# A change to a kernel

A Trainium2 kernel in Tile. Each change is traced through the code before it is run; then its result is given, and at the end why.

## The inputs

From the reference program:

~~~python
kernel_name = 'mk_perceiver_d2_seqx_r2_9e5c8c'
~~~

The reference program's inputs, by name, type and shape:

~~~text
x: float32 [8, 64, 512]
ctx_1024: float32 [8, 1601, 512]
mask_BxS2_bf1: bool [8, 1601]
L0_xattn_Wq: float32 [1024, 512]
L0_xattn_Wkv: float32 [2048, 512]
L0_xattn_Wout: float32 [512, 1024]
L0_xattn_b_out: float32 [512]
L0_attn_q_w: float32 [1024, 512]
L0_attn_k_w: float32 [256, 512]
L0_attn_v_w: float32 [256, 512]
L0_attn_o_w: float32 [512, 1024]
L0_attn_dw_r: float32 [512, 1, 7]
L0_attn_pw_r: float32 [512, 512]
L0_attn_dw_i: float32 [512, 1, 7]
L0_attn_pw_i: float32 [512, 512]
L0_attn_gate_w: float32 [512, 512]
L0_attn_alpha_raw: float32 [1]
L0_ffn_W_proj: float32 [512, 512]
L0_ffn_b_proj: float32 [512]
L0_ffn_W_gate: float32 [512, 8]
L0_ffn_W1: float32 [8, 512, 2048]
L0_ffn_b1: float32 [8, 2048]
L0_ffn_ln1_g: float32 [8, 2048]
L0_ffn_ln1_b: float32 [8, 2048]
L0_ffn_W2: float32 [8, 2048, 512]
L0_ffn_b2: float32 [8, 512]
L0_ffn_ln_g: float32 [512]
L0_ffn_ln_b: float32 [512]
L1_xattn_Wq: float32 [512, 512]
L1_xattn_bq: float32 [512]
L1_xattn_Wk: float32 [512, 512]
L1_xattn_bk: float32 [512]
L1_xattn_Wv: float32 [512, 512]
L1_xattn_bv: float32 [512]
L1_xattn_Wp: float32 [512, 512]
L1_xattn_bp: float32 [512]
L1_xattn_q_gamma: float32 [32]
L1_xattn_q_beta: float32 [32]
L1_xattn_k_gamma: float32 [32]
L1_xattn_k_beta: float32 [32]
L1_attn_Wq: float32 [512, 512]
L1_attn_Wk: float32 [512, 512]
L1_attn_Wv: float32 [512, 512]
L1_attn_u: float32 [16, 32]
L1_attn_v: float32 [16, 32]
L1_attn_Wo: float32 [512, 512]
L1_attn_bo: float32 [512]
L1_ffn_w1: float32 [2048, 512]
L1_ffn_b1: float32 [2048]
L1_ffn_w2: float32 [512, 2048]
L1_ffn_b2: float32 [512]
~~~

## The kernel

This version passes the check below. Parts that the changes do not touch are left out, as marked.

~~~python
from contextlib import ExitStack
import numpy as np
import concourse.bass as bass
import concourse.tile as tile
from concourse import mybir
from concourse.bass import ds, ts
from concourse.masks import make_identity
F32 = mybir.dt.float32
BF16 = mybir.dt.bfloat16
U8 = mybir.dt.uint8
U32 = mybir.dt.uint32
AF = mybir.ActivationFunctionType
ALU = mybir.AluOpType
AX = mybir.AxisListType
PSUM = bass.MemoryType.PSUM
DRAM = bass.MemoryType.DRAM
P = 128
B, S, D = 8, 64, 512
NT = B * S // P
DC = D // P
# ... lines 21 to 24 left out
FMAX = float(np.finfo(np.float32).max)
# ... lines 26 to 92 left out
NPAIR = LAST // 2
# ... lines 94 to 101 left out
def l0_xattn(K, x, d, ternary, kept):
    tc, nc = K.tc, K.nc
    with ExitStack() as es:
        wp = es.enter_context(tc.tile_pool(name="a_w", bufs=1))
        cp = es.enter_context(tc.tile_pool(name="a_ctx", bufs=NPAIR))
        dp = es.enter_context(tc.tile_pool(name="a_d", bufs=1, space=DRAM))
# ... lines 108 to 124 left out
        def load_columns(b, half=0):
            pairs = []
            for i in range(NPAIR):
                q = cp.tile([P, 7, QH], F32, tag="pair", name="ctxT")
# ... lines 129 to 138 left out
            if not half:
                for i, q in enumerate(pairs):
                    tc.keep_in_program_order(nc.sync.dma_start(kept[b][:, i], q))
            return pairs
        def load_rows(b):
            pairs = []
            for i in range(NPAIR):
                q = cp.tile([P, 7, QH], F32, tag="pair", name="ctx")
# ... lines 147 to 174 left out
                    ps = ps_m.tile([P, HALF], F32, tag="mm", name="vt_ps")
# ... lines 176 to 181 left out
                ps = ps_m.tile([P, QH], F32, tag="mm", name="vl_ps")
# ... lines 183 to 199 left out
            ps = ps_m.tile([P, HALF], F32, tag="mm", name="kl_ps")
# ... lines 201 to 210 left out
            ps = ps_m.tile([P, NG, B], F32, tag="mm", name="kkT_ps")
# ... lines 212 to 216 left out
            ps = ps_m.tile([P, NG, S], F32, tag="mm", name="row_ps")
# ... lines 218 to 254 left out
                ps = ps_m.tile([P, DC, P], F32, tag="mm", name="xt_ps")
# ... lines 256 to 270 left out
                ps = ps_m.tile([P, HALF], F32, tag="mm", name="q_ps")[:, :REST]
# ... lines 272 to 276 left out
                ps = ps_m.tile([P, HALF], F32, tag="mm", name="row_ps")[:, :REST]
# ... lines 278 to 281 left out
                    pair = [ps_m.tile([P, HALF], F32, tag="mm", name="qk_ps")[:, :REST] for _ in range(2)]
# ... lines 283 to 330 left out
                pair = [(ps_m.tile([P, DC, 2, S], F32, tag="mm", name="qk_ps") if j else bank([P, DC, 2, S], "qk_ps")) for _ in range(2)]
# ... lines 332 to 365 left out
        ps = ps_m.tile([P, B * NK], F32, tag="mm", name="m_ps")
# ... lines 367 to 379 left out
            ternary.scales(ps_m.tile([P, 16], F32, tag="mm", name="w_ps"), ones[:, 0:1])
# ... lines 381 to 470 left out
                ps = ps_m.tile([P, HALF], F32, tag="mm", name="s_ps")
# ... lines 472 to 518 left out
            ps = ps_m.tile([P, 4, P], F32, tag="mm", name="m_ps")
# ... lines 520 to 523 left out
            ps = ps_m.tile([P, HALF], F32, tag="mm", name="top_ps")
# ... lines 525 to 527 left out
        def softmax(s, top, tail):
            parts = []
            nc.vector.tensor_sub(tail[:TAIL], tail[:TAIL], top[:TAIL])
            nc.scalar.activation(tail[:TAIL], tail[:TAIL], AF.Exp)
            for k in range(0, LAST, 2):
                n = 2
                nc.vector.tensor_sub(s[:, k : k + n], s[:, k : k + n], top.unsqueeze(1).to_broadcast([P, n, HALF]))
                nc.scalar.activation(s[:, k : k + n], s[:, k : k + n], AF.Exp)
# ... lines 536 to 605 left out
            sums = ps_m.tile([P, NG // 2, S], F32, tag="mm", name="sum_ps")
# ... lines 607 to 610 left out
            ps = ps_m.tile([P, NG // 2, S], F32, tag="mm", name="v_ps")
# ... lines 612 to 627 left out
        def load_out():
            weights = []
            for k in range(0, NG, 3):
                w = cp.tile([P, 7, QH], F32, tag="pair", name="wo")[:, :6, :]
# ... lines 632 to 638 left out
            ps = ps_m.tile([P, D], F32, tag="mm", name="o_ps")
# ... lines 640 to 646 left out
        before = mixed = projection = None
# ... lines 648 to 678 left out
                finish()
                project()
                mixed = step - 1, attend(b0, half0, before, load_rows(b0))
            if step < 2 * B:
                before = softmax(s, top, tail)
            if step == 0:
                values_of_tails(left)
                keys_of_left(left, qT1)
            if step == 3:
                some(5 * NG)
                aside = of_weights()
        finish()
        project()
        for _ in aside:
            pass
NLOW = 4
NHIGH = 29
KS = 7
PADL = NHIGH + KS - 1
def fourier_constants():
    n = np.arange(S)
    f = np.arange(S // 2 + 1)
    ang = 2 * np.pi * ((f[:, None] * n[None, :]) % S) / S
    fwd = np.stack([np.cos(ang), -np.sin(ang)])
    w = np.where((f == 0) | (f == S // 2), 1.0, 2.0)[:, None] / S
    inv = np.stack([w * np.cos(ang), -w * np.sin(ang)])
    inv[1, 0] = inv[1, S // 2] = 0.0
    conv = np.zeros((2, S, 2, 2, PADL))
    ihigh = np.zeros((2, 2, 64, 2, S))
    mix = np.zeros((2, S, 2, S))
    spread = np.zeros((NT, 2, NT, 64))
    for b in range(2):
        at = slice(b * NHIGH, (b + 1) * NHIGH)
        for part in range(2):
            conv[b, :, part, b, KS - 1 :] = fwd[part, NLOW:].T
            ihigh[:, part, at, b, :] = inv[part, NLOW:]
            mix[b, :, b, :] += fwd[part, NLOW:].T @ inv[part, NLOW:]
        for t in range(NT):
            spread[t, b, t, at] = 1.0
    low = np.zeros((B, S, B, 2, NLOW))
    ilow = np.zeros((B, 2, NLOW, B, S))
    for b in range(B):
        for part in range(2):
            low[b, :, b, part] = fwd[part, :NLOW].T
            ilow[b, part, :, b] = inv[part, :NLOW]
    group = np.arange(64) // NLOW
    apart = np.where(group[:, None] == group[None, :], 0.0, -FMAX)
    f32 = {
        "c_conv": conv.reshape(P, 4 * PADL),
        "c_mix": mix.reshape(P, P),
        "c_ihigh": ihigh.transpose(0, 2, 1, 3, 4).reshape(P, 2 * P),
        "c_spread": spread.reshape(B, NT * 64),
        "c_low": low.reshape(NT, P, 64),
        "c_ilow": np.tile(ilow.reshape(64, B * S), (2, 1)),
        "c_twice": np.tile(np.eye(64), (2, 1)),
        "c_apart": np.concatenate([apart, apart]),
    }
    return {k: v.astype(np.float32) for k, v in f32.items()}
def l0_attn(K, x, d, after_loads, fold):
    tc, nc = K.tc, K.nc
    with ExitStack() as es:
        cp = es.enter_context(tc.tile_pool(name="b_c", bufs=1, side="right", reuse_waits="tile"))
        xp = es.enter_context(tc.tile_pool(name="b_x", bufs=1, side="right", reuse_waits="tile"))
        stp = es.enter_context(tc.tile_pool(name="b_st", bufs=2, side="right", reuse_waits="tile"))
        wp = es.enter_context(tc.tile_pool(name="b_w", bufs=1, reuse_waits="tile"))
        bp = es.enter_context(tc.tile_pool(name="b_b", bufs=1, reuse_waits="tile"))
        rp = es.enter_context(tc.tile_pool(name="b_r", bufs=2, reuse_waits="tile"))
        pm = es.enter_context(tc.tile_pool(name="b_ps", bufs=4, space=PSUM))
        ph = es.enter_context(tc.tile_pool(name="b_psh", bufs=4, space=PSUM))
        def weight(pool, name, shape, src):
            t = pool.tile(shape, F32, tag=name, name=name)
            nc.sync.dma_start(t, src)
            return t
        def const(name):
            a = d[name]
            return weight(cp, name, list(a.shape), a)
        def chunked(name):
            a = d[name]
            return weight(wp, name, [P, DC, a.shape[1]], a.rearrange("(c p) n -> p c n", p=P))
        low = weight(cp, "c_low", [P, NT, 64], d["c_low"].rearrange("t p n -> p t n"))
        conv, twice = const("c_conv"), const("c_twice")
        dw = weight(cp, "L0a_dw", [P, DC, 2, KS], d["L0a_dw"])
        qw, kw, vw = chunked("L0a_qwT"), chunked("L0a_kwT"), chunked("L0a_vwT")
        apart, spread = const("c_apart"), const("c_spread")
        gw = chunked("L0a_gwT")
        alpha = cp.tile([P, 2], F32, tag="alpha", name="alpha")
        raw = cp.tile([P, 1], F32, tag="alpha_raw", name="alpha_raw")
        nc.sync.dma_start(raw, d["L0a_alpha"].unsqueeze(0).partition_broadcast(P))
        ow = weight(wp, "L0a_ow", [P, 4, 2, D], d["L0a_ow"].rearrange("c h p n -> p c h n"))
        pw = [chunked("L0a_pwrT"), chunked("L0a_pwiT")]
        mix, ilow = const("c_mix"), const("c_ilow")
        ihigh = weight(cp, "c_ihigh", [P, 2, P], d["c_ihigh"].rearrange("p (r n) -> p r n", r=2))
        xn = xp.tile([P, NT, D], F32, tag="xn", name="xn")
        K.layernorm(stp, x, xn)
        def half(i):
            return ds(64 * (i % 2), 64)
        after_loads(bp)
        xl = bp.tile([P, D], F32, tag="xl", name="xl")
        ps = pm.tile([P, D], F32, tag="mm", name="xl_ps")
        for t in range(NT):
            nc.tensor.matmul(ps[half(t)], lhsT=low[:, t, :], rhs=xn[:, t, :], start=t < 2, stop=t >= 2)
        nc.vector.tensor_copy(xl, ps)
        wide = [P, DC * 2 * NT * 2 * PADL]
        xc = bp.tile(wide, F32, tag="xc", name="xc").rearrange(
            "p (c r t b l) -> p c r t b l", c=DC, r=2, t=NT, b=2
        )
        def channels(c):
            for t in range(NT):
                ps = pm.tile([P, 2, 2, 2, PADL], F32, tag="mm", name="xc_ps")
                for i in range(2):
                    nc.tensor.matmul(
                        ps[:, i].rearrange("p r b l -> p (r b l)"),
                        lhsT=xn[:, t, ts(c + i, P)],
                        rhs=conv,
                        start=True,
                        stop=True,
                    )
                for i in range(2):
                    K.copy(xc[:, c + i, :, t], ps[:, i])
        channels(0)
        xlT = bp.tile([P, DC, 64], F32, tag="xlT", name="xlT")
        ps = pm.tile([P, DC, 64], F32, tag="mm", name="xlT_ps")
# ... lines 801 to 808 stand in the diff
        ps = pm.tile([P, D], F32, tag="mm", name="q_ps")
        for c in range(DC):
            for h in range(2):
                nc.tensor.matmul(
                    ps[half(h)], lhsT=xlT[:, c, :], rhs=qw[:, c, ts(h, D)], start=c == 0, stop=c == DC - 1
                )
        nc.scalar.mul(q, ps, 64**-0.5)
        channels(2)
        ps = pm.tile([P, 4, 2, 64], F32, tag="mm", name="qT_ps")
        for g in range(4):
            nc.tensor.transpose(ps[:, g].rearrange("p a n -> p (a n)"), q[:, ts(g, P)], K.ident)
        for h in range(2):
            r = half(h)
            nc.scalar.copy(
                qb[r, :, r].rearrange("p (a g) n -> p a g n", a=2), ps[r].rearrange("p g a n -> p a g n")
            )
        v = bp.tile([64, 256], F32, tag="v", name="v")
        k = bp.tile([P, 4, 2, 64], F32, tag="k", name="k")[64:]
        ps = pm.tile([P, 256], F32, tag="mm", name="kv_ps")
        for c in range(DC):
            for h, w in enumerate((vw, kw)):
                nc.tensor.matmul(ps[half(h)], lhsT=xlT[:, c, :], rhs=w[:, c, :], start=c == 0, stop=c == DC - 1)
        nc.vector.tensor_copy(
            k, ps[64:].rearrange("p (g n) -> p g n", n=64).unsqueeze(2).to_broadcast([64, 4, 2, 64])
        )
        nc.scalar.copy(v, ps[:64])
        kT = bp.tile([P, 4, 64], F32, tag="kT", name="kT")
        ps = pm.tile([P, 4, 64], F32, tag="mm", name="kT_ps")
        for g in range(4):
            nc.tensor.transpose(ps[:, g, :], k[:, g].rearrange("p a n -> p (a n)"), K.ident[64:, 64:])
        nc.vector.tensor_copy(kT, ps)
        s = bp.tile([P, NG, 64], F32, tag="s", name="s")
        ps = pm.tile([P, NG, 64], F32, tag="mm", name="s_ps")
        for g in range(NG):
            nc.tensor.matmul(ps[:, g, :], lhsT=qb[:, g, :], rhs=kT[:, g // 2, :], start=True, stop=True)
# ... lines 844 to 857 stand in the diff
        nc.vector.tensor_scalar_mul(fused, xl, alpha[:, 1:2])
        p = pairs_attend(
            K, bp, pm, s, rs, [v[:, ds(64 * (g // 2), 64)] for g in range(NG)], 64, shared=True
        )
        pT = bp.tile([P, 4, P], F32, tag="pT", name="pT")
        ps = pm.tile([P, 4, P], F32, tag="mm", name="pT_ps")
        for i in range(4):
            nc.tensor.transpose(ps[:, i, :], p[:, ts(i, 2), :].rearrange("p g e -> p (g e)"), K.ident)
        nc.vector.tensor_copy(pT, ps)
        ps = pm.tile([P, D], F32, tag="mm", name="a_ps")
        for n in range(8):
            nc.tensor.matmul(
                ps[half(n)],
                lhsT=pT[:, n // 2, half(n)],
                rhs=ow[:, n // 2, n % 2, :],
                start=n < 2,
                stop=n >= 6,
            )
        nc.vector.scalar_tensor_tensor(fused, ps, alpha[:, 0:1], fused, ALU.mult, ALU.add)
        fold(pm, "mm")
        z = bp.tile([P, DC, 2, NT, 64], F32, tag="z", name="z")
        nc.gpsimd.memset(z.rearrange("p c r t n -> p (c r t) n")[:, :, 2 * NHIGH :], 0.0)
        hs = [[ph.tile([P, D], F32, tag="h", name="h_ps") for _ in range(2)] for _ in range(2)]
        for c in range(DC):
            for part in range(2):
                y = rp.tile([P, B, NHIGH], F32, tag="y", name="y", bufs=4)
                src = xc[:, c, part].rearrange("p t b l -> p (t b) l")
                for j in range(KS):
                    w = dw[:, c, part, j : j + 1]
                    if j == 0:
                        nc.scalar.mul(y, src[:, :, ds(j, NHIGH)], w)
                    else:
                        nc.vector.scalar_tensor_tensor(y, src[:, :, ds(j, NHIGH)], w, y, ALU.mult, ALU.add)
                nc.scalar.activation(
                    z[:, c, part, :, : 2 * NHIGH], y.rearrange("p (t b) l -> p t (b l)", b=2), AF.Gelu
                )
                for u in range(2):
                    nc.tensor.matmul(
                        hs[u][part],
                        lhsT=z[:, c, part, ts(u, 2), :].rearrange("p t n -> p (t n)"),
                        rhs=pw[part][:, c, :],
                        start=c == 0,
                        stop=c == DC - 1,
                    )
        a = bp.tile(wide, F32, tag="xc", name="a")[:, : 4 * D].rearrange("p (u r n) -> p u r n", u=2, r=2)
        for u in range(2):
            gate = rp.tile([P, D], F32, tag="gate", name="gate")
            ps = pm.tile([P, D], F32, tag="mm", name="gate_ps")
            nc.tensor.matmul(ps, lhsT=spread[:, ts(u, P)], rhs=gates, start=True, stop=True)
            nc.scalar.copy(gate, ps)
            for part in range(2):
                nc.vector.tensor_mul(a[:, u, part, :], hs[u][part], gate)
            ys = [pm.tile([P, D], F32, tag="mm", name="y_ps") for _ in range(2)]
            for i in range(2):
                nc.tensor.matmul(ys[i], lhsT=ilow[:, ts(2 * u + i, P)], rhs=fused, start=True, stop=False)
            for i in range(2):
                nc.tensor.matmul(ys[i], lhsT=mix, rhs=xn[:, 2 * u + i, :], start=False, stop=False)
            for part in range(2):
                for i in range(2):
                    r = ds(64 * i, 64)
                    nc.tensor.matmul(
                        ys[i], lhsT=ihigh[r, part, :], rhs=a[r, u, part, :], start=False, stop=part == 1
                    )
            for i in range(2):
                nc.vector.tensor_add(x[:, 2 * u + i, :], x[:, 2 * u + i, :], ys[i])
def softmax_rows(K, pool, s):
    nc = K.nc
    shape = list(s.shape)
    m = pool.tile([P, NG], F32, tag="sm_m", name="sm_m")
# ... lines 927 to 933 stand in the diff
def pairs_attend(K, pool, psum, s, rs, vs, e, shared):
    nc = K.nc
    pT = pool.tile([64, NG, P], F32, tag="pa_pT", name="pa_pT")
    for g in range(0, NG, 4):
        ps = psum.tile([P, 4, P], F32, tag="mm", name="pa_t")
        for i in range(4):
            nc.tensor.transpose(ps[:64, i, :], s[:, g + i, :], K.ident)
        K.copy(pT[:, ds(g, 4), :], ps[:64])
    o = pool.tile([P, NG, e], F32, tag="pa_o", name="pa_o")
    ps = psum.tile([P, NG, 64], F32, tag="mm", name="pa_ps")
    for g in range(NG):
        nc.tensor.matmul(ps[:, g, :], lhsT=pT[:, g, :], rhs=vs[g], start=True, stop=True)
    own_heads(K, o, ps, rs, e, shared)
    return o
def own_heads(K, o, ps, rs, e, shared=False):
    if shared:
        K.nc.vector.tensor_mul(o, ps, rs.unsqueeze(2).to_broadcast([P, NG, e]))
        return
    for h in range(2):
        r = ds(64 * h, 64)
        K.nc.vector.tensor_mul(
            o[r], ps[r, :, ds(e * h, e)], rs[r].unsqueeze(2).to_broadcast([64, NG, e])
        )
E_ = 8
HID = 2048
CAP = 128
def routing_constants():
    i = np.arange(P)
    return {
        "c_before": (i[:, None] < i[None, :]).astype(np.float32),
        "c_slot": np.broadcast_to(i.astype(np.float32), (P, P)),
        "c_order": np.broadcast_to((E_ - np.arange(E_)).astype(np.float32), (P, NT, E_)),
    }
class Experts:
    MORE = 2
    def __init__(self, K, pool, d):
        self.K, self.pool, self.d = K, pool, d
        self.more = None
        self.held = {}
    def load_projection(self, gate):
        nc, d = self.K.nc, self.d
        self.wg, self.folded, self.bias = gate
        nc.sync.dma_start(self.wg, d["L0f_gate"].rearrange("(c p) n -> p c n", p=P))
        self.turned, self.wpj = (self.pool.tile([P, DC, 512], F32, tag="w2", name=n) for n in ("wpT", "wpj"))
        for t, name in (self.turned, "L0f_WpT"), (self.wpj, "L0f_Wp"):
            nc.sync.dma_start(t, d[name].rearrange("(c p) n -> p c n", p=P))
    def fold(self, psum, tag):
        nc = self.K.nc
        ps = psum.tile([P, 512], F32, tag=tag, name="gate_ps")
        for i in range(DC):
            for c in range(DC):
                nc.tensor.matmul(
                    ps[:, ts(i, E_)], lhsT=self.turned[:, c, ts(i, P)], rhs=self.wg[:, c, :E_],
                    start=c == 0, stop=c == DC - 1,
                )
        for c in range(DC):
            nc.tensor.matmul(
                ps[:E_, 64:65], lhsT=self.wg[:, c, :E_], rhs=self.wg[:, c, E_:], start=c == 0, stop=c == DC - 1
            )
        nc.vector.tensor_copy(self.folded.rearrange("p c e -> p (c e)"), ps[:, : DC * E_])
        nc.vector.tensor_scalar_mul(self.bias, self.K.ident[:E_, :E_], ps[:E_, 64:65])
    def place(self, i, tag):
        pool = self.pool if self.more is None or i % (4 + self.MORE) < 4 else self.more
        return pool.tile([P, DC, 512], F32, tag=tag, name=tag)
    def load(self, e):
        if e >= E_:
            return
        nc, d = self.K.nc, self.d
        w1, w2 = [], []
        for n in range(4):
            t = self.place(4 * e + n, "w1")
            nc.sync.dma_start(t, d["L0f_W1"][e, :, ts(n, 512)].rearrange("(c p) n -> p c n", p=P))
            w1.append(t)
        for n in range(4):
            t = self.pool.tile([P, DC, 512], F32, tag="w2", name="w2")
            nc.sync.dma_start(t, d["L0f_W2"][e, ts(n, 512), :].rearrange("(c p) n -> p c n", p=P))
            w2.append(t)
        self.held[e] = w1, w2
def l0_ffn(K, x, d, experts, slots, done, ahead):
    tc, nc = K.tc, K.nc
    with ExitStack() as es:
        wp = es.enter_context(tc.tile_pool(name="c_w", bufs=1, reuse_waits="tile"))
        bp = es.enter_context(tc.tile_pool(name="c_b", bufs=1, reuse_waits="tile"))
        lp = es.enter_context(tc.tile_pool(name="c_l", bufs=2, reuse_waits="tile"))
        experts.more = es.enter_context(tc.tile_pool(name="c_m", bufs=experts.MORE, reuse_waits="tile"))
        ph = es.enter_context(tc.tile_pool(name="c_psh", bufs=4, space=PSUM, reuse_waits="tile"))
        pt = es.enter_context(tc.tile_pool(name="c_pst", bufs=2, space=PSUM, reuse_waits="tile"))
        pm = es.enter_context(tc.tile_pool(name="c_psm", bufs=2, space=PSUM, reuse_waits="tile"))
# ... lines 1022 to 1026 left out
        before = weight("c_before", [P, P], d["c_before"])
# ... lines 1028 to 1035 left out
        xf = bp.tile([P, NT, D], F32, tag="xf", name="xf")
        key = bp.tile([P, NT], F32, tag="key", name="key")
        index = bp.tile([P, NT], U32, tag="index", name="index")
        op = es.enter_context(tc.tile_pool(name="c_o", bufs=1, reuse_waits="tile"))
        chosen = [op.tile([P, NT, P], F32, tag=f"chosen{e}", name="chosen") for e in range(2)]
        with tc.tile_pool(name="c_q", bufs=1, reuse_waits="tile") as qp:
# ... lines 1042 to 1058 left out
            one = qp.tile([P, NT, E_], F32, tag="one", name="one")
# ... lines 1060 to 1065 left out
            earlier = qp.tile([P, NT, E_], F32, tag="earlier", name="earlier")
# ... lines 1067 to 1086 left out
            for t in range(NT):
                ps = pm.tile([P, D], F32, tag="mm", name="xf_ps")
# ... lines 1089 to 1102 left out
        def gather(e):
# ... lines 1104 to 1108 left out
            ps = pm.tile([P, DC, CAP], F32, tag="mm", name="tok_ps")
# ... lines 1110 to 1126 left out
        class Hidden:
# ... lines 1128 to 1158 left out
            def out(self):
                ps = pm.tile([P, D], F32, tag="mm", name="oe_ps")
# ... lines 1161 to 1169 left out
        after = gather(1)
# ... lines 1171 to 1192 left out
        o = bp.tile([P, NT, D], F32, tag="xf", name="o")
# ... lines 1194 to 1215 left out
        self.K, self.d, self.pool, self.queries = K, d, keys, queries
# ... lines 1217 to 1238 left out
        self.sums = [self.pool.tile([P, 4 * P], F32, tag=f"sums{i}", name="sums") for i in range(2)]
# ... lines 1240 to 1258 left out
GROUPS = NPAIR // PAIRS
# ... lines 1260 to 1262 left out
        self.before = None
# ... lines 1264 to 1280 left out
        self.before = mul, take, x_, p5
# ... lines 1282 to 1291 left out
        self.before = None
# ... lines 1293 to 1295 left out
def l1_xattn(K, x, d, ahead, queries_done, in_last, kept):
    tc, nc = K.tc, K.nc
    SET = 2 * P
    with ExitStack() as es:
        dp = es.enter_context(tc.tile_pool(name="d_d", bufs=1, space=DRAM))
        ep = es.enter_context(tc.tile_pool(name="d_e", bufs=1, reuse_waits="tile"))
        cp = es.enter_context(tc.tile_pool(name="d_c", bufs=GROUPS, reuse_waits="tile"))
# ... lines 1303 to 1315 left out
        def load(b, g):
            q = cp.tile([P, PAIRS, 7, QH], F32, tag="ctxT", name="ctxT")
# ... lines 1318 to 1334 left out
        ones, minus_half, sums = ahead.ones, ahead.minus_half, ahead.sums
# ... lines 1336 to 1340 left out
        spread = dp.tile([B, P, DC, S], F32, tag="spread", name="spread")
        ps = bank([P, DC], "bk_ps")
        nc.tensor.matmul(ps, lhsT=ahead.across, rhs=bk, start=True, stop=True)
# ... lines 1344 to 1444 left out
        with tc.tile_pool(name="d_q", bufs=1, reuse_waits="tile") as tq, tc.tile_pool(name="d_l", bufs=2, reuse_waits="tile") as lp:
# ... lines 1446 to 1490 left out
            for t in range(NT):
# ... lines 1492 to 1510 left out
                nc.sync.dma_start(spread[ds(2 * t, 2)].rearrange("b p c q -> p c b q"), qs)
# ... lines 1512 to 1517 left out
        def queries_of(b, c):
            for i in range(4):
                r = ds(DH * i, DH)
                nc.sync.dma_start(qb[c][r, i, :], spread[b, r, c, :])
        def scores(c, r, spare=False):
            if spare:
                s = cp.tile([P, PAIRS, 7, QH], F32, tag="ctxT", name="s").rearrange("p u k (h q) -> p (u k) h q", q=S)
# ... lines 1525 to 1557 left out
        def exponentials(s, m=None):
# ... lines 1559 to 1568 left out
            for k0, n in (0, 7), (7, NK - 7):
                part = s[:, ds(k0, n)]
                nc.vector.tensor_sub(part, part, top.to_broadcast([P, n, 2 * P]))
                nc.scalar.activation(part, part, AF.Exp)
# ... lines 1573 to 1579 left out
        def attend(c, s, total, acc, rs):
            for k in range(NK):
                for j in range(2):
# ... lines 1583 to 1589 left out
                    if k == j == 0:
                        tc.keep_in_program_order(product)
# ... lines 1592 to 1699 left out
    of = np.arange(P) // DH % 2
# ... lines 1701 to 1704 left out
class TernaryWeights:
# ... lines 1706 to 1720 left out
    def pass_by(self, piece, i):
        w = piece([D], "wraw").rearrange("p a b -> p (a b)")
        self.tc.keep_in_program_order(self.nc.scalar.dma_start(self.shaped(w, i), self.from_[i]))
# ... lines 1724 to 1726 left out
    def measure(self, w, i):
        self.tc.keep_in_program_order(
# ... lines 1729 to 1738 left out
    def round(self, w, i):
        nc, n = self.nc, i // 8
        q = w.bitcast(BF16)[:, :1024]
        keep = self.tc.keep_in_program_order
# ... lines 1743 to 1754 left out
def rms_levels(K, pool, y, top, mean_square, scale=1.0, eps=None):
# ... lines 1756 to 1767 left out
def l1_tail(K, x, d, w, known):
    tc, nc = K.tc, K.nc
    FIRST = NT - 1
    with ExitStack() as es:
        def early_pool(name):
            return es.enter_context(tc.tile_pool(name=name, bufs=1, reuse_waits="tile"))
# ... lines 1774 to 1777 left out
        dp = es.enter_context(tc.tile_pool(name="e_d", bufs=1, space=DRAM))
        pe = es.enter_context(tc.tile_pool(name="e_pse", bufs=3, space=PSUM))
        pm = es.enter_context(tc.tile_pool(name="e_psm", bufs=3, space=PSUM))
# ... lines 1781 to 1909 left out
        def probabilities(t):
            p = ring("j", "p")
            qu = groups[t // FIRST].qu[:, :, t % FIRST]
            halves = of_pairs(pm, "mm", qu, lambda r, c, b: kT[r, c, ds((2 * t + b) * S, S)], "s_ps")
# ... lines 1914 to 1920 left out
            nc.scalar.activation(rows, rows, AF.Exp)
# ... lines 1922 to 1925 left out
        def turn(p):
            pT = ring("j", "pT").rearrange("p j c b k -> p j c (b k)")
            for j in range(2):
                ps = pm.tile([P, D], F32, tag="mm", name="pT_ps")
# ... lines 1930 to 1933 left out
        def attend(t, pT):
            o = [
                pm.tile([P, D], F32, tag="mm", name="o_ps").rearrange("p (c h q) -> p c h q", c=DC, h=2)
# ... lines 1937 to 1956 left out
        def out(t, oT):
            ps = pm.tile([P, D], F32, tag="mm", name="out_ps")
# ... lines 1959 to 2013 left out
        def layer2(t, h, level):
# ... lines 2015 to 2017 left out
            ps = pm.tile([P, D], F32, tag="mm", name="o2_ps")
# ... lines 2019 to 2025 left out
        keys(first, pm, "mm")
        p = probabilities(0)
        last.turn()
        values(first, pm, "mm")
# ... lines 2030 to 2049 left out
def program(tc, d):
    nc = tc.nc
    with tc.tile_pool(name="const", bufs=1) as cp, tc.tile_pool(name="memory", bufs=1, space=DRAM) as memory:
        K = Ctx(tc, cp)
        x = cp.tile([P, NT, D], F32, tag="x", name="x")
        nc.sync.dma_start(x[:, 0, :], d["x"][:P])
        w = TernaryWeights(K, cp, memory, d)
# ... lines 2057 to 2059 left out
        with tc.tile_pool(name="experts", bufs=4) as ep, tc.tile_pool(name="gate", bufs=1, reuse_waits="tile") as gp:
# ... lines 2061 to 2076 left out
            ahead = Ahead(
                K, d,
                keys.enter_context(tc.tile_pool(name="keys", bufs=1, side="right")),
                queries.enter_context(tc.tile_pool(name="queries", bufs=1, side="right")),
# ... lines 2081 to 2083 left out
        with tc.tile_pool(name="early", bufs=NT - 1) as sp:
# ... lines 2085 to 2175 left out
~~~

## The check

Each version is built for the chip and then run in the instruction-level simulator with its race detector on. The run must end, and the outputs must be finite and agree with the reference within bounds. A version can fail by a data race, a semaphore race, a deadlock, NaN or inf, wrong values, a read of memory that it has not written, or a refusal by the build. The simulator fills memory that was never written with NaN and refuses most reads of bytes that still belong to an earlier tile. Tile gives a tile its slot at its first write; tiles of one tag take their slots in the order in which the code first writes them, while other ready work may be reordered; a deadlock over slots is found when the kernel is built.

## Change 1, to the kernel above

~~~diff
--- before.py
+++ after.py
@@ -801,8 +801,9 @@
         for c in range(DC):
             nc.tensor.matmul(ps[:, c, :], lhsT=xl[:, ts(c, P)], rhs=twice, start=True, stop=True)
         nc.vector.tensor_copy(xlT, ps)
-        mT = bp.tile([P, DC, B], F32, tag="mT", name="mT")
-        nc.vector.tensor_scalar_mul(mT, xlT.rearrange("p c (b k) -> p c b k", b=B)[:, :, :, 0], 1.0 / S)
+        mT = bp.tile([P, DC, 32], F32, tag="mT", name="mT")
+        nc.gpsimd.memset(mT, 0.0)
+        nc.vector.tensor_scalar_mul(mT[:, :, :B], xlT.rearrange("p c (b k) -> p c b k", b=B)[:, :, :, 0], 1.0 / S)
         qb = bp.tile([P, NG, P], F32, tag="qb", name="qb")
         nc.gpsimd.memset(qb, 0.0)
         q = bp.tile([P, D], F32, tag="q", name="q")
@@ -844,14 +845,16 @@
         nc.vector.tensor_add(s, ps, apart.unsqueeze(1).to_broadcast([P, NG, 64]))
         rs = softmax_rows(K, rp, s)
         gates = bp.tile([B, D], F32, tag="gates", name="gates")
-        ps = pm.tile([P, D], F32, tag="mm", name="g_ps")
+        by_rows = bp.tile([P, P], F32, tag="by_rows", name="by_rows")
+        ps = pm.tile([P, P], F32, tag="mm", name="g_ps")
         for c in range(DC):
             for i in range(4):
                 nc.tensor.matmul(
-                    ps[ds(32 * i, B), :P], lhsT=mT[:, c, :], rhs=gw[:, c, ts(i, P)], start=c == 0, stop=c == DC - 1
+                    ps[ds(32 * i, 32)], lhsT=mT[:, c, :], rhs=gw[:, c, ts(i, P)], start=c == 0, stop=c == DC - 1
                 )
+        tc.keep_in_program_order(nc.scalar.activation(by_rows, ps, AF.Sigmoid))
         for i in range(4):
-            nc.scalar.activation(gates[:, ts(i, P)], ps[ds(32 * i, B), :P], AF.Sigmoid)
+            nc.gpsimd.tensor_copy(gates[:, ts(i, P)], by_rows[ds(32 * i, B)])
         nc.scalar.activation(alpha[:, 0:1], raw, AF.Sigmoid)
         nc.vector.tensor_scalar(alpha[:, 1:2], alpha[:, 0:1], -1.0, 1.0, ALU.mult, ALU.add)
         fused = bp.tile([P, D], F32, tag="fused", name="fused")
@@ -927,7 +930,7 @@
     rs = pool.tile([P, NG], F32, tag="sm_rs", name="sm_rs")
     nc.vector.tensor_reduce(m, s, AX.X, ALU.max)
     nc.vector.tensor_sub(s, s, m.unsqueeze(2).to_broadcast(shape))
-    nc.scalar.activation(s, s, AF.Exp)
+    K.tc.keep_in_program_order(nc.scalar.activation(s, s, AF.Exp))
     nc.vector.tensor_reduce(m, s, AX.X, ALU.add)
     nc.vector.reciprocal(rs, m)
     return rs
~~~

### Trace

1. The diff, hunk by hunk.
- Hunk 1: `mT` (pool `bp`, bufs=1, tag "mT") grows from [128, 4, 8] to [128, 4, 32] fp32. A `nc.gpsimd.memset(mT, 0.0)` is added. The VectorE multiply now writes `mT[:, :, :B]`.
- Hunk 2a: new SBUF tile `by_rows` [128, 128] fp32 in `bp`, tag "by_rows". The PSUM tile `g_ps` (pool `pm`, tag "mm", bufs=4) shrinks from [128, 512] to [128, 128]. Each matmul writes `ps[ds(32 * i, 32)]` with a 32-column `lhsT`.
- Hunk 2b: one Sigmoid over all of `ps` into `by_rows`, wrapped in `tc.keep_in_program_order`. The four small Sigmoids become four `nc.gpsimd.tensor_copy` from `by_rows[ds(32 * i, B)]` into `gates[:, ts(i, P)]`.
- Hunk 3: the Exp in `softmax_rows` is wrapped in `K.tc.keep_in_program_order`.

2. Hunk 1, who writes `mT`. Constants: B = 8, S = 64, DC = 512 / 128 = 4. The memset covers 4 × 32 × 4 = 512 bytes on each of 128 partitions. The multiply then writes columns 0 to 7 of each of the four chunks. Its source, `xlT` as [128, 4, 8, 8] at `k = 0`, has shape [128, 4, 8], equal to `mT[:, :, :8]`. Can the memset land after the multiply and erase the means? Both access one pool tile on overlapping bytes, the memset first in the code, and Tile tracks write-after-write on a tile, so VectorE waits for GpSimd. Columns 8 to 31 hold 0.0 before any matmul reads them. `mT` is in SBUF, a legal target for GpSimd.

3. Neighbours of the memset on GpSimd: the next printed instruction is `nc.gpsimd.memset(qb, 0.0)`, another tile, with no read. The two have no bytes in common.

4. Hunk 2a, shapes. `lhsT=mT[:, c, :]` is [128, 32], so M = 32. `rhs=gw[:, c, ts(i, P)]` is [128, 128], so N = 128. The output `ps[ds(32 * i, 32)]` is [32, 128].
- c = 0, i = 0: partitions 0 to 31, start=True.
- c = 0, i = 1: partitions 32 to 63, start=True.
- c = 2, i = 2: partitions 64 to 95, neither flag, reads `gw[:, 2, 256:384]`.
- c = 3, i = 3: partitions 96 to 127, stop=True, reads `gw[:, 3, 384:512]`.
The output starts are 0, 32, 64 and 96, the four column tile positions, and 128 fp32 columns are 512 bytes, inside one bank.

5. Four accumulation groups are open in one bank at once. Does a later `start=True` clear an earlier group's written-bits? The Trainium skill, "PSUM — Partial Sum Buffer", states that a first matmul clears the bank only on the 32-partition quadrants it writes, and that groups in different quadrants of a bank are independent. Group i writes exactly quadrant i. So at c = 1 each group finds its own bits set and adds. The same page warns of two TensorE writes from different row tiles into one bank × quadrant; here every matmul has K = 128 from partition 0 and there is a single row tile.

6. What the Sigmoid reads. `nc.scalar.activation(by_rows, ps, AF.Sigmoid)` reads 128 partitions × 128 columns of PSUM. Is any of it unwritten? Each quadrant gets all 32 partitions from its group, which is what the widening to 32 columns gives. Row 32i + b for b < 8 holds the sum over c of `mT[:, c, b]` against `gw`, the value the old version produced at `ps[ds(32 * i, B), :P]`. Rows 32i + 8 to 32i + 31 hold zero weights times the finite loaded `gw`, that is 0.0, and Sigmoid gives 0.5. No NaN comes from the padding. The read follows all 16 matmuls through the tile dependency, and it is the only reader of the bank.

7. Slots of tag "mm". The count of `pm.tile` calls is unchanged, and a PSUM tile is padded to one bank, so `g_ps` still takes one of four slots. Its release now comes after one activation instead of four.

8. Hunk 2b, the copies.
- i = 0: `by_rows[0:8]` to `gates[0:8, 0:128]`.
- i = 1: `by_rows[32:40]` to `gates[0:8, 128:256]`.
- i = 2: `by_rows[64:72]` to `gates[0:8, 256:384]`.
- i = 3: `by_rows[96:104]` to `gates[0:8, 384:512]`.
Shapes are [8, 128] on both sides, fp32, both in SBUF, so the ban on GpSimd in PSUM is respected. The four copies fill all of `gates` [8, 512] with the values that the removed Sigmoids wrote. The destinations are disjoint and no copy reads what another writes. The writer of `by_rows` is ScalarE, ordered by the tile dependency. The reader `nc.tensor.matmul(ps, lhsT=spread[:, ts(u, P)], rhs=gates, ...)` depends on all four copies through the tile `gates`.

9. Is a GpSimd copy from partition 32, 64 or 96 to partition 0 allowed? The Trainium skill, "GPSIMD Engine Reference", states that core k owns partitions 16k to 16k + 15 for ordinary compute, and its reach table gives core 0 partitions 0-15, 32-47, 64-79 and 96-111. All four sources and the destination lie in that set. The table concerns extended addressing, though, and the Trainium skill does not say whether a plain copy with differing start partitions is accepted by the build. Every start is quadrant-aligned and the partitions come from dim 0 only. This question is not closed by a printed line; it stays as an open risk, and it would show as a refusal.

10. Program order on ScalarE. The kept instructions in this stage are the Exp on `s` and then the Sigmoid into `by_rows`. Can the added order close a cycle? The Exp needs `s`, from `s_ps`, an earlier "mm" tile. The Sigmoid needs `g_ps`, written later in the code. `g_ps` needs a slot freed by an earlier "mm" tile (`qT_ps`, four allocations back after `kv_ps`, `kT_ps`, `s_ps`), whose readers are the `nc.scalar.copy` into `qb`, which the Exp already depends on. The kept order equals the code's order, so each added edge points from an earlier line to a later one, as the data edges and the slot edges of tag "mm" in this stage do. No cycle forms from such edges. Other callers of `softmax_rows`, if any, are left out.

11. Removed waits. The four removed Sigmoids carried the waits on the matmuls and the signals to the `gates` reader. Tile regenerates both for the new chain: matmuls, Sigmoid, copies, `gate_ps` matmul. No semaphore is written by hand in the diff.

12. Space. `mT` grows by 512 − 128 = 384 bytes and `by_rows` adds 512 bytes, 896 bytes per partition before padding. The total cannot be formed, since the pools alive beside `bp` are partly left out.

13. Weighing. Steps 2 to 8 found every new read covered by a writer and the values of `gates` equal to the old ones; step 10 found no cycle. The riskiest read is the Sigmoid over all of `ps`, closed by `nc.gpsimd.memset(mT, 0.0)` together with the output `ps[ds(32 * i, 32)]`. Two possible refusals remain, neither shown by the printed lines: the partition-shifting GpSimd copy and the small SBUF growth. No fault is certain on any schedule. The forecast is that the version passes.

Verdict before the run: it passes the check (chance of passing: 77 in 100).

### Result

The version passed the check. It also gave the right result on a Trainium2 chip.

## Why change 1 passed

A near version failed with a data race:

~~~text
PsumBankConflict: PSUM bank conflict (core 0): PE WRITE(gate_ps_9658) and the earlier PE WRITE(gate_ps_9658) both use PSUM bank 0, partitions 0-31, and nothing orders them: the earlier instruction is PE instruction #4067 and engine PE is only synchronized with PE instructions through #4030. PSUM collision: two Tensor Engine matmuls from different row tiles (stationary operands at SBUF partitions 0 and 32, tiling mode 32x128) write the same PSUM bank quadrant (partitions 0-127 and 0-127) without ordering. The PE array runs different row tiles of one tiling mode concurrently; on trn2 this is NRT error 1004 (PSUM_COLLISION) at 4 or more fp32 columns per matmul and silently wrong sums at 1-2 col [cut]
~~~

From that version to this one (the hunks that bear on the fault; one other is left out):

~~~diff
--- before.py
+++ after.py
@@ -760,8 +760,5 @@
         dw = weight(cp, "L0a_dw", [P, DC, 2, KS], d["L0a_dw"])
         qw, kw, vw = chunked("L0a_qwT"), chunked("L0a_kwT"), chunked("L0a_vwT")
-        apart = const("c_apart")
-        spread = cp.tile([P, NT * 64], F32, tag="c_spread", name="c_spread")
-        for i in range(4):
-            nc.sync.dma_start(spread[ds(32 * i, B)], d["c_spread"])
+        apart, spread = const("c_apart"), const("c_spread")
         gw = chunked("L0a_gwT")
         alpha = cp.tile([P, 2], F32, tag="alpha", name="alpha")
@@ -848,5 +845,6 @@
         nc.vector.tensor_add(s, ps, apart.unsqueeze(1).to_broadcast([P, NG, 64]))
         rs = softmax_rows(K, rp, s)
-        gates = bp.tile([P, P], F32, tag="gates", name="gates")
+        gates = bp.tile([B, D], F32, tag="gates", name="gates")
+        by_rows = bp.tile([P, P], F32, tag="by_rows", name="by_rows")
         ps = pm.tile([P, P], F32, tag="mm", name="g_ps")
         for c in range(DC):
@@ -855,5 +853,7 @@
                     ps[ds(32 * i, 32)], lhsT=mT[:, c, :], rhs=gw[:, c, ts(i, P)], start=c == 0, stop=c == DC - 1
                 )
-        nc.scalar.activation(gates, ps, AF.Sigmoid)
+        tc.keep_in_program_order(nc.scalar.activation(by_rows, ps, AF.Sigmoid))
+        for i in range(4):
+            nc.gpsimd.tensor_copy(gates[:, ts(i, P)], by_rows[ds(32 * i, B)])
         nc.scalar.activation(alpha[:, 0:1], raw, AF.Sigmoid)
         nc.vector.tensor_scalar(alpha[:, 1:2], alpha[:, 0:1], -1.0, 1.0, ALU.mult, ALU.add)
@@ -907,7 +907,5 @@
             gate = rp.tile([P, D], F32, tag="gate", name="gate")
             ps = pm.tile([P, D], F32, tag="mm", name="gate_ps")
-            for i in range(4):
-                r = ds(32 * i, B)
-                nc.tensor.matmul(ps[:, ts(i, P)], lhsT=spread[r, ts(u, P)], rhs=gates[r], start=True, stop=True)
+            nc.tensor.matmul(ps, lhsT=spread[:, ts(u, P)], rhs=gates, start=True, stop=True)
             nc.scalar.copy(gate, ps)
             for part in range(2):
~~~

The fragile place is how the sigmoid result, whose input lies in four quadrants of `g_ps`, reaches the `gate_ps` matmul. The near version left it on the same four partition blocks in SBUF as `gates` [128, 128], loaded `spread` at `ds(32 * i, B)`, and issued four matmuls with `lhsT=spread[r, ts(u, P)], rhs=gates[r]` into `ps[:, ts(i, P)]`. Their operands start at partitions 0, 32, 64 and 96, four row tiles, and 4 × 128 fp32 columns are one bank. The message names stationary operands at partitions 0 and 32, which fits `i` = 0 and 1.

The rule stands in the message and in the Trainium skill, "PSUM — Partial Sum Buffer", which agree: TensorE writes from different row tiles of one tiling mode into one bank × quadrant collide unless software orders them. The near version's disjoint columns did not avert the report.

This version keeps one row tile. `nc.gpsimd.tensor_copy(gates[:, ts(i, P)], by_rows[ds(32 * i, B)])` gathers the four blocks onto partitions 0 to 7, so `nc.tensor.matmul(ps, lhsT=spread[:, ts(u, P)], rhs=gates, start=True, stop=True)` is the bank's single writer. The four groups in `g_ps` are column tiles on separate quadrants, which that page allows. The passing kernel also uses row tiles, `lhsT=ihigh[r, part, :]`, but each writes its own tile `ys[i]`.

The trace in hindsight. Steps 5, 6 and 8 decided it: one quadrant per group, all 128 partitions written before the Sigmoid, and `gates` filled by the copies. Step 5 tested row tiles on `g_ps` only and did not note that the copies keep `gate_ps` to one row tile. The result settles both doubts: the build accepted the partition-shifting GpSimd copy of step 9, the chip run gave right values with it, and the 896 bytes of step 12 fit. Step 10 rested on the unprinted behaviour of `keep_in_program_order` and on an assumed slot rotation to `qT_ps`, and it left other callers of `softmax_rows` open. Step 4 inferred the 512 columns of `gw`.

To carry over. When a change leaves data spread over 32-partition blocks, check the start partition of `lhsT` and `rhs` in every matmul that consumes it. Blocks used as different row tiles of one tiling mode that write one bank × quadrant need another bank or quadrant each (separate PSUM tiles, for example), a gather to one start partition first, or software that orders them.
